# A change to a kernel

A Trainium2 kernel in raw Bass. Each change is traced through the code before it is run; then its result is given, and at the end why.

## The inputs

From the reference program:

~~~python
kernel_name = 'mk_gnn_preln_d2_gnn_r64_4edf25'
~~~

The reference program's inputs, by name, type and shape:

~~~text
x: float32 [100000, 64]
src: int32 [25000]
dst: int32 [25000]
edge_attr_32: float32 [25000, 32]
L0_gnn_W: float32 [64, 128]
L0_gnn_b: float32 [64]
L1_gnn_msg_w1: float32 [2, 96, 64]
L1_gnn_msg_b1: float32 [2, 64]
L1_gnn_msg_w2: float32 [2, 64, 64]
L1_gnn_msg_b2: float32 [2, 64]
L1_gnn_upd_w1: float32 [128, 64]
L1_gnn_upd_b1: float32 [64]
L1_gnn_upd_w2: float32 [64, 64]
L1_gnn_upd_b2: float32 [64]
~~~

## The kernel

This version passes the check below. Parts that the changes do not touch are left out, as marked.

~~~python
import concourse.bass as bass
from concourse import mybir
from collections import namedtuple
# ... lines 4 to 9 stand in the diff
def gnn_program(nc, x, src, dst, edge_attr, gnn_w, gnn_b, msg_w1, msg_b1, msg_w2, msg_b2,
                upd_w1, upd_b1, upd_w2, upd_b2, out):
    N, D = x.shape
    E = src.shape[0]
    DE = edge_attr.shape[1]
    P = 128
    G = 16
    CHUNK = P * G
    NFULL = N // CHUNK
    STEPS = NFULL + 1
    PREST = (N - NFULL * CHUNK) // G
    assert PREST * G + NFULL * CHUNK == N
    Q = 4
    T = STEPS * Q
    assert (T - Q) * P < E <= T * P
    EPAD = T * P
    TF = E // P
    EREST = E - TF * P
    H = T // 2
    UNROLL = 4
    assert STEPS % UNROLL == 1
    GD = G * D
    QD = Q * D
    NBLK = GD // P
    R1 = D + 1
    EPS = 1e-5
    SENT = 1 << 17
    x1_d = nc.dram_tensor("x1_scratch", (N + EPAD, D), FP32, kind="Internal").ap()
    agg_d = nc.dram_tensor("agg_scratch", (N + EPAD, D), FP32, kind="Internal").ap()
    ctx = ExitStack()
    with ctx:
        def sb(name, shape, dt=FP32):
            return ctx.enter_context(nc.sbuf_tensor(name, shape, dt))
        def pb(name, cols):
            return ctx.enter_context(nc.psum_tensor(name, [P, cols], FP32))
        def sem(name):
            return ctx.enter_context(nc.semaphore(name))
        def sems(name, n):
            return [sem(f"{name}{k}") for k in range(n)]
# ... lines 49 to 54 stand in the diff
        src_idx = sb("src_idx", [P, T], I32)
        end_idx = sb("end_idx", [P, T], I32)
        dst_f = sb("dst_f", [P, T])
        next_f = sb("next_f", [P, T])
        spare_f = sb("spare_f", [P, T])
        spare_i = sb("spare_i", [P, T], I32)
        dst_pair = sb("dst_pair", [P, T, 2])
        w_raw = sb("w_raw", [P, 2, P])
        w_bd = sb("w_bd", [P, 2, P])
        u1_bd = sb("u1_bd", [P, P])
        u2_bd = sb("u2_bd", [P, P])
        w1h = sb("w1h", [P, 2, P])
        w1e = sb("w1e", [P, Q, P])
# ... lines 68 to 72 left out
        b2sum = sb("b2sum", [D, P])
        b2u = sb("b2u", [1, Q, D])
# ... lines 75 to 90 stand in the diff
        stats = sb("stats", [P, 3, G + Q])
        stat = stats[:, :, 0:G]
        state = stats[:, :, G:G + Q]
        eps = sb("eps", [P, 1])
        cols = [sb(f"cols{k}", [P, Q, 2]) for k in range(2)]
# ... lines 96 to 101 left out
        hid = [sb(f"hid{k}", [P, Q * P]) for k in range(2)]
        psD = pb("psD", 512)
        psT = [pb(f"psT{k}", 512) for k in range(2)]
        psY = pb("psY", 1024)
        psE = pb("psE", 512)
        psR = pb("psR", 512)
        psH = pb("psH", 512)
# ... lines 109 to 115 stand in the diff
            with eng.Fori(1, turns + 1 - peel) as k:
                for u in range(UNROLL):
                    body(k * UNROLL + u, k, u)
            for k in range(turns + 1 - peel, turns):
                for u in range(UNROLL):
                    body(k * UNROLL + u, k, u)
            body(STEPS - 1, turns, 0)
        FILLED_ROWS = 3
        psP = [psD, psH]
        w_loaded = sem("w_loaded")
        rows_loaded = sem("rows_loaded")
        filled = sem("filled")
        pool_const = sem("pool_const")
        rows_conv = sem("rows_conv")
        idxT = sem("idxT")
# ... lines 131 to 136 stand in the diff
        agg_zeroed = sem("agg_zeroed")
        a_x = sems("a_x", UNROLL)
        a_gath = sems("a_gath", UNROLL)
        a_stored = sems("a_stored", UNROLL)
        a_scat = sems("a_scat", UNROLL)
        b_x = sems("b_x", UNROLL)
        b_agg = sems("b_agg", 2)
        b_gath = sems("b_gath", UNROLL)
        b_ea = sems("b_ea", UNROLL)
        b_scat = sems("b_scat", UNROLL)
        b_stored = sems("b_stored", UNROLL)
        def stage(prefix, names):
# ... lines 149 to 162 stand in the diff
            return t[bass.ds(i * CHUNK, CHUNK), :].rearrange("(p g) d -> p (g d)", p=P)
        def node_rest(t):
            return t[NFULL * CHUNK:N, :].rearrange("(p g) d -> p (g d)", p=PREST)
        @block.sync
        def _(sp):
            sp.wait_ge(filled, FILLED_ROWS)
            for k, (v, first) in enumerate(((src, 0), (dst, 0), (dst, 1))):
# ... lines 170 to 175 left out
                             v[first + H * P:first + full * P].rearrange("(q c) -> q c", c=P)
                             ).then_inc(rows_loaded, 16)
# ... lines 178 to 183 stand in the diff
                for half in range(2):
                    sp.dma_start(w_raw[lo:lo + D, half, lo:lo + D], gnn_w[:, half * D:(half + 1) * D]
                                 ).then_inc(w_loaded, 16)
                sp.dma_start(u1_bd[lo:lo + D, lo:lo + D], upd_w1[0:D, :]).then_inc(w_loaded, 16)
                sp.dma_start(u2_bd[lo:lo + D, lo:lo + D], upd_w2[:, :]).then_inc(w_loaded, 16)
                for layer in range(2):
                    sp.dma_start(w1h[lo:lo + D, a, layer * D:(layer + 1) * D], msg_w1[layer, 0:D, :]
                                 ).then_inc(w_loaded, 16)
                sp.dma_start(ub1c[lo:lo + D, :], upd_b1.rearrange("(f o) -> f o", o=1)).then_inc(w_loaded, 16)
                sp.dma_start(b2c[:, a:a + 1], msg_b2[a, :].rearrange("(f o) -> f o", o=1)
                             ).then_inc(w_loaded, 16)
            for q in range(Q):
                for layer in range(2):
                    sp.dma_start(w1e[q * DE:(q + 1) * DE, q, layer * D:(layer + 1) * D],
                                 msg_w1[layer, D:D + DE, :]).then_inc(w_loaded, 16)
# ... lines 199 to 206 stand in the diff
                else:
                    sp.dma_start(xin[u][:, :], node_chunk(t, i)).then_inc(landed[u], 16)
            def store_x(t, i, u, stored):
                if isinstance(i, int) and i == STEPS - 1:
                    sp.dma_start(node_rest(t), xin[u][0:PREST, :]).then_inc(stored[u], 16)
                else:
                    sp.dma_start(node_chunk(t, i), xin[u][:, :]).then_inc(stored[u], 16)
            load_x(x, 0, 0, 0, a_x)
            load_x(x, 1, 0, 1, a_x)
            per = EPAD // P
            spare = x1_d[N:N + EPAD, :].rearrange("(p g) d -> p g d", p=P)
            for g0 in range(0, per, G):
                g1 = min(per, g0 + G)
                sp.dma_start(spare[:, g0:g1, :], zeros[:, 0:(g1 - g0) * D].rearrange("p (g d) -> p g d", d=D)
                             ).then_inc(spare_zeroed, 16)
# ... lines 222 to 228 stand in the diff
                    sp.dma_start(node_rest(agg_d), zeros[0:PREST, :]).then_inc(agg_zeroed, 16)
                else:
# ... lines 231 to 239 stand in the diff
                if isinstance(i, int) and i == STEPS - 1:
                    e0 = i * Q * P
# ... lines 242 to 247 left out
                else:
                    sp.dma_start(ea[u][:, :].rearrange("p (q c) -> p q c", c=DE),
# ... lines 250 to 259 stand in the diff
                    sp.dma_start(agg[s][:, :], node_chunk(agg_d, i)).then_inc(b_agg[s], 16)
            load_x(x1_d, 0, 0, 0, b_x)
            load_agg(0, 0)
            load_x(x1_d, 1, 0, 1, b_x)
            def step_b(i, k, u):
                v = (u + 2) % UNROLL
                kv = k + (u + 2) // UNROLL
                wait(sp, b_stored[v], kv * 16)
                if not (isinstance(i, int) and i + 2 >= STEPS):
                    load_x(x1_d, i + 2 if not isinstance(i, int) or i + 2 < NFULL else STEPS - 1, kv, v, b_x)
                if not (isinstance(i, int) and i + 1 >= STEPS):
                    wait(sp, bd.p1, i)
# ... lines 272 to 285 stand in the diff
                                           in1=xv, op0=ALU.mult, op1=ALU.add).then_inc(s.xc, 1)
        def norm_square(act, s, i, centered, squared):
            act.wait_ge(s.xc, i + 1)
            wait(act, s.ss, i)
            nc.scalar.activation(squared[:, :], centered[:, :], ACT.Square, scale=D ** -0.5).then_inc(s.sq, 1)
        def norm_var(dve, s, i, squared, st):
            dve.wait_ge(s.sq, i + 1)
            nc.vector.tensor_reduce(st[:, 1, :], squared[:, :].rearrange("p (g d) -> p g d", d=D), AX.X,
                                    ALU.add).then_inc(s.ss, 1)
        def norm_std(act, s, i, st):
            act.wait_ge(s.ss, i + 1)
            nc.scalar.activation(st[:, 1, :], st[:, 1, :], ACT.Sqrt, bias=eps[:, 0:1]).then_inc(s.std, 1)
        def norm_rstd(dve, s, i, st):
            dve.wait_ge(s.std, i + 1)
            nc.vector.reciprocal(st[:, 2, :], st[:, 1, :]).then_inc(s.rstd, 1)
        def norm_relu(dve, s, i, centered, st, to, done=None):
            n = st.shape[2]
            dve.wait_ge(s.rstd, i + 1)
            nc.vector.scalar_tensor_tensor(out=to[:, :].rearrange("p (g d) -> p g d", d=D),
                                           in0=centered[:, :].rearrange("p (g d) -> p g d", d=D), scalar=0.0,
                                           in1=st[:, 2, :].unsqueeze(2).to_broadcast([P, n, D]),
                                           op0=ALU.max, op1=ALU.mult).then_inc(done or s.h, 1)
        def transposes(to, of, n, done):
            for j in range(n):
                last = nc.tensor.transpose(to[:, j * P:(j + 1) * P], of[:, j * P:(j + 1) * P], ident[:, :])
            last.then_inc(done, 1)
        def dst_columns(i, b):
            return nc.vector.tensor_copy(cols[b][:, :, :], dst_pair[:, bass.ds(i * Q, Q), :])
        def dst_rows(pe, s, i, b):
            pe.wait_ge(s.cols, i + 1)
            wait(pe, s.same, i)
            for q in range(Q):
                last = nc.tensor.transpose(psD[:, q * P:(q + 1) * P], cols[b][:, q, 0:1].to_broadcast([P, P]),
                                           ident[:, :])
            last.then_inc(s.dstb, 1)
        def dst_compare(dve, s, i, b):
            dve.wait_ge(s.dstb, i + 1)
            wait(dve, s.run_pe, Q * (i - 1))
            nc.vector.tensor_tensor(
# ... lines 325 to 342 stand in the diff
            dve.wait_ge(s.run, (i + 1) * Q)
            nc.vector.tensor_scalar(rdeg[:, 0:Q], run[b][:, :, D], by, None, op).then_inc(s.deg, 1)
            dve.wait_ge(s.deg, i + 1)
            nc.vector.reciprocal(rdeg[:, Q:2 * Q], rdeg[:, 0:Q]).then_inc(s.rdeg, 1)
            dve.wait_ge(s.rdeg, i + 1)
            nc.vector.tensor_tensor(edge_rows[:, bass.ds(i * QD, QD)].rearrange("p (q d) -> p q d", d=D),
                                    run[b][:, :, 0:D], rdeg[:, Q:2 * Q].unsqueeze(2).to_broadcast([P, Q, D]),
                                    ALU.mult).then_inc(s.rows, 1)
        @block.gpsimd
        def _(pool):
# ... lines 353 to 359 stand in the diff
                                    fill=0.0, base=1 - P, channel_multiplier=1).then_inc(pool_const, 1)
            def gather(table, j, landed):
                wait(pool, landed[j % UNROLL], 16 * Q * (j // UNROLL))
# ... lines 363 to 367 left out
            def scatter(table, j, landed, op):
                wait(pool, landed[j % UNROLL], 16 * Q * (j // UNROLL))
                for t in range(j * Q, (j + 1) * Q):
                    nc.gpsimd.indirect_dma_start(
                        out=table, out_offset=bass.IndirectOffsetOnAxis(ap=end_idx[:, t:t + 1], axis=0),
                        in_=edge_rows[:, t * D:(t + 1) * D], in_offset=None, compute_op=op
                    ).then_inc(landed[j % UNROLL], 16)
            pool.wait_ge(idx_ready, 2)
# ... lines 376 to 384 stand in the diff
                pool.wait_ge(a_scat[u], 16 * Q * ((STEPS - 1 - u) // UNROLL + 1))
            for j in range(STEPS):
                gather(x1_d[:, :], j, b_gath)
# ... lines 388 to 394 stand in the diff
                nc.vector.memset(rows_i[k][:, :], pad).then_inc(filled, 1)
            for t, v in fills:
                nc.vector.memset(t[:], v).then_inc(filled, 1)
# ... lines 398 to 407 stand in the diff
            nc.vector.tensor_copy(src_idx[:, :], psH[:, 0:T]).then_inc(idx_ready, 1)
            dve.wait_ge(idxT, 2)
            nc.vector.tensor_copy(dst_f[:, :], psE[:, 0:T]).then_inc(prep, 1)
            nc.vector.tensor_copy(dst_pair[:, :, 0], psE[:, 0:T]).then_inc(prep, 1)
            dve.wait_ge(idxT, 3)
            nc.vector.tensor_copy(next_f[:, :], psR[:, 0:T]).then_inc(prep, 1)
            nc.vector.memset(dst_pair[:, 0:1, 1], -1.0).then_inc(prep, 1)
            dve.wait_ge(prep, 6)
            nc.vector.tensor_scalar(dst_pair[:, 1:T, 1], dst_f[:, 0:T - 1], sel[:, 0:1], sel[:, 1:2],
                                    ALU.mult, ALU.add).then_inc(prep, 1)
            dve.wait_ge(prep, 7)
            nc.vector.tensor_tensor(next_f[:, :], next_f[:, :], dst_f[:, :], ALU.not_equal).then_inc(prep, 1)
            nc.vector.tensor_tensor(dst_f[:, :], dst_f[:, :], spare_f[:, :], ALU.subtract).then_inc(prep, 1)
            dve.wait_ge(prep, 9)
# ... lines 422 to 432 stand in the diff
            nc.vector.tensor_copy(w2t[:, :], psT[1][0:D, 0:P]).then_inc(w_prep, 1)
            dve.wait_ge(w_pe, 2)
            nc.vector.tensor_copy(w2u[:, :], psY[:, 0:D]).then_inc(w_prep, 1)
            nc.vector.tensor_copy(b2u[:, :, :], psY[0:1, D:2 * D].unsqueeze(1).to_broadcast([1, Q, D])
                                  ).then_inc(w_prep, 1)
            def edge_view(i):
# ... lines 439 to 529 stand in the diff
                nc.scalar.copy(eaT[b][:, :], psE[:, QD:QD + P]).then_inc(be.eaT, 1)
                act.wait_ge(be.hid_pe, i + 1)
                wait(act, be.w, i - 1)
                nc.scalar.activation(hid[b][:, :], psH[:, :], ACT.Relu, bias=b1c[:, 0:1]).then_inc(be.hid, 1)
                act.wait_ge(be.w, i + 1)
# ... lines 535 to 547 stand in the diff
                    nc.scalar.activation(hid[half][:, :], psP[half][:, :], ACT.Relu, bias=ub1c[:, 0:1]
                                         ).then_inc((bd.r0, bd.r1)[half], 1)
# ... lines 550 to 556 stand in the diff
                    last = nc.tensor.transpose(to[:, a * H:(a + 1) * H], rows_f[k][:, a * P:(a + 1) * P],
                                               ident[0:H, 0:H])
                last.then_inc(idxT, 1)
            pe.wait_ge(w_loaded, 16 * W_DMAS)
# ... lines 561 to 612 stand in the diff
                    nc.tensor.matmul(psH[:, a * QD:(a + 1) * QD], w1h[:, a, :], hTe[b][:, :], start=a == 0,
                                     stop=False)
                pe.wait_ge(be.eaT, i + 1)
                for q in range(Q):
                    at = ((q % 2) * 2 + q // 2) * P
                    last = nc.tensor.matmul(psH[:, at:at + P], w1e[:, q, :], eaT[b][:, :], start=False,
# ... lines 619 to 623 left out
                for q in range(Q):
                    at = ((q % 2) * 2 + q // 2) * P
                    last = nc.tensor.matmul(psY[:, q * D:(q + 1) * D], hid[b][:, at:at + P], w2u[:, :],
# ... lines 627 to 630 left out
            def step_bd(i, k, u):
# ... lines 632 to 634 left out
                for half in range(2):
                    pe.wait_ge((bd.hT0, bd.hT1)[half], i + 1)
                    wait(pe, (bd.r0, bd.r1)[half], i)
                    nc.tensor.matmul(psP[half][:, :], u1_bd[:, :], hT[b][:, half * 512:(half + 1) * 512],
                                     start=True, stop=False)
                    for j in range(4):
                        at = half * 512 + j * P
# ... lines 642 to 648 stand in the diff
def kernel(**inputs):
    import numpy as _np
# ... lines 651 to 664 left out
~~~

## The check

Each version is built for the chip and then run in the instruction-level simulator with its race detector on. The run must end, and the outputs must be finite and agree with the reference within bounds. A version can fail by a data race, a semaphore race, a deadlock, NaN or inf, wrong values, a read of memory that it has not written, or a refusal by the build. The simulator fills memory that was never written with NaN and refuses most reads of bytes that still belong to an earlier tile.

## Change 1, to the kernel above

~~~diff
--- before.py
+++ after.py
@@ -4,6 +4,7 @@
 from contextlib import ExitStack
 FP32 = mybir.dt.float32
 I32 = mybir.dt.int32
+BF16 = mybir.dt.bfloat16
 ALU = mybir.AluOpType
 ACT = mybir.ActivationFunctionType
 AX = mybir.AxisListType
@@ -49,6 +50,7 @@
         ident = sb("ident", [P, P])
         zeros = sb("zeros", [P, GD])
         ones = sb("ones", [1, P])
+        ones3 = sb("ones3", [3, P], BF16)
         sel = sb("sel", [P, 2])
         rows_i = [sb(f"rows_i{k}", [H, 2 * P], I32) for k in range(3)]
         rows_f = [sb(f"rows_f{k}", [H, 2 * P]) for k in range(3)]
@@ -75,16 +77,23 @@
         b1c = sb("b1c", [P, 1])
         ub1c = sb("ub1c", [P, 1])
         brow = sb("brow", [1, 2, D])
-        gb = sb("gb", [1, NBLK, D])
-        ub2 = sb("ub2", [1, NBLK, D])
+        left = sb("left", [1, 2, D])
+        parts = sb("parts", [1, 2, 3, NBLK, D], BF16)
+        bias3 = sb("bias3", [3, 2, NBLK * D], BF16)
+        first_f = sb("first_f", [1, STEPS + 1])
+        bound_i = sb("bound_i", [1, STEPS], I32)
+        bound_f = sb("bound_f", [1, STEPS])
+        less = sb("less", [1, STEPS, STEPS])
+        need_f = sb("need_f", [1, 2, STEPS])
+        need = sb("need", [1, 2, STEPS], I32)
         edge_rows = sb("edge_rows", [P, T * D])
         xin = [sb(f"xin{k}", [P, GD]) for k in range(UNROLL)]
         agg = [sb(f"agg{k}", [P, GD]) for k in range(2)]
-        xc = sb("xc", [P, GD])
+        xc = [sb(f"xc{k}", [P, GD]) for k in range(2)]
         sq = sb("sq", [P, GD])
         h = [sb(f"h{k}", [P, GD]) for k in range(2)]
         hT = [sb(f"hT{k}", [P, GD]) for k in range(2)]
-        xce = sb("xce", [P, QD])
+        xce = [sb(f"xce{k}", [P, QD]) for k in range(2)]
         sqe = sb("sqe", [P, QD])
         he = [sb(f"he{k}", [P, QD]) for k in range(2)]
         hTe = [sb(f"hTe{k}", [P, QD]) for k in range(2)]
@@ -109,7 +118,9 @@
         def wait(eng, s, value):
             if not isinstance(value, int) or value > 0:
                 eng.wait_ge(s, value)
-        def steps(eng, body, peel=1):
+        def real(i):
+            return not isinstance(i, int) or 0 <= i < STEPS
+        def steps(eng, body, peel=2):
             turns = STEPS // UNROLL
             for u in range(UNROLL):
                 body(u, 0, u)
@@ -131,6 +142,12 @@
         prep = sem("prep")
         w_prep = sem("w_prep")
         w_pe = sem("w_pe")
+        bias_loaded = sem("bias_loaded")
+        bias_split = sem("bias_split")
+        bias_moved = sem("bias_moved")
+        need_ready = sem("need_ready")
+        x1_landed = sem("x1_landed")
+        agg_landed = sem("agg_landed")
         run_filled = sem("run_filled")
         idx_ready = sem("idx_ready")
         spare_zeroed = sem("spare_zeroed")
@@ -149,14 +166,14 @@
             return namedtuple(prefix, names)(*(sem(f"{prefix}_{n}") for n in names))
         LN = ["sum", "xc", "sq", "ss", "std", "rstd", "h"]
         SEG = ["cols", "dstb", "same", "msg", "run_pe", "run", "deg", "rdeg", "rows"]
-        ad = stage("ad", LN + ["tr0", "tr1", "hT0", "hT1", "y0", "y1", "x1"])
+        ad = stage("ad", LN + ["tr0", "tr1", "hT0", "hT1", "y0", "y1", "x1_0", "x1"])
         ae = stage("ae", LN + SEG + ["tr", "hT", "w"])
         bd = stage("bd", LN + ["tr0", "tr1", "hT0", "hT1", "p0", "p1", "r0", "r1", "y0", "y1", "out"])
         be = stage("be", LN + SEG + ["tr", "hT", "eatr", "eaT", "hid_pe", "hid", "w"])
-        fills = [(zeros, 0.0), (w_raw, 0.0), (u1_bd, 0.0), (u2_bd, 0.0), (w1h, 0.0), (w1e, 0.0), (ones, 1.0), (eps, EPS)]
+        fills = [(zeros, 0.0), (w_raw, 0.0), (u1_bd, 0.0), (u2_bd, 0.0), (w1h, 0.0), (w1e, 0.0), (ones, 1.0), (eps, EPS), (ones3, 1.0)]
         FILLED_ALL = FILLED_ROWS + len(fills)
         RUN_FILLED = 3
-        W_DMAS = 2 * (2 + 2 + 2 + 2) + 2 * Q + 5
+        W_DMAS = 2 * (2 + 2 + 2 + 2) + 2 * Q + 3
         SPARE_DMAS = -(-(EPAD // P) // G)
         block = ctx.enter_context(nc.Block())
         def node_chunk(t, i):
@@ -178,6 +195,13 @@
                 sp.dma_start(rows_i[k][full - H:full - H + 1, P:P + rest],
                              v[first + full * P:first + n].rearrange("(q c) -> q c", q=1)
                              ).then_inc(rows_loaded, 16)
+            sp.dma_start(brow[:, 0, :], gnn_b.rearrange("(o f) -> o f", o=1)).then_inc(bias_loaded, 16)
+            sp.dma_start(brow[:, 1, :], upd_b2.rearrange("(o f) -> o f", o=1)).then_inc(bias_loaded, 16)
+            sp.wait_ge(bias_split, 8)
+            for n in range(2):
+                for part in range(3):
+                    sp.dma_start(bias3[part:part + 1, n, :], parts[0:1, n, part, :, :].rearrange("p a d -> p (a d)")
+                                 ).then_inc(bias_moved, 16)
             sp.wait_ge(filled, FILLED_ALL)
             for a in range(2):
                 lo = a * D
@@ -199,8 +223,6 @@
             sp.dma_start(w2[:, :], msg_w2.rearrange("l f o -> (l f) o")).then_inc(w_loaded, 16)
             sp.dma_start(u1b[:, :], upd_w1[D:2 * D, :]).then_inc(w_loaded, 16)
             sp.dma_start(b1c[:, :], msg_b1.rearrange("l (f o) -> (l f) o", o=1)).then_inc(w_loaded, 16)
-            sp.dma_start(brow[:, 0, :], gnn_b.rearrange("(o f) -> o f", o=1)).then_inc(w_loaded, 16)
-            sp.dma_start(brow[:, 1, :], upd_b2.rearrange("(o f) -> o f", o=1)).then_inc(w_loaded, 16)
             def load_x(t, i, k, u, landed):
                 if isinstance(i, int) and i == STEPS - 1:
                     sp.dma_start(xin[u][0:PREST, :], node_rest(t)).then_inc(landed[u], 16)
@@ -222,7 +244,9 @@
             def step_a(i, k, u):
                 v = (u + 2) % UNROLL
                 kv = k + (u + 2) // UNROLL
-                wait(sp, a_stored[v], kv * 16)
+                if kv if isinstance(kv, int) else True:
+                    sp.wait_ge(a_stored[v], kv * 16)
+                    sp.sem_inc(x1_landed, 1)
                 if not (isinstance(i, int) and i + 2 >= STEPS):
                     load_x(x, i + 2 if not isinstance(i, int) or i + 2 < NFULL else STEPS - 1, kv, v, a_x)
                 if isinstance(i, int) and i == STEPS - 1:
@@ -231,9 +255,11 @@
                     sp.dma_start(node_chunk(agg_d, i), zeros[:, :]).then_inc(agg_zeroed, 16)
                 sp.wait_ge(ad.x1, i + 1)
                 store_x(x1_d, i, u, a_stored)
-            steps(sp, step_a, peel=2)
+            steps(sp, step_a)
+            for i in (STEPS - 2, STEPS - 1):
+                sp.wait_ge(a_stored[i % UNROLL], 16 * (i // UNROLL + 1))
+                sp.sem_inc(x1_landed, 1)
             for u in range(UNROLL):
-                sp.wait_ge(a_stored[u], 16 * ((STEPS - 1 - u) // UNROLL + 1))
                 sp.wait_ge(a_scat[u], 16 * Q * ((STEPS - 1 - u) // UNROLL + 1))
             def step_ea(i, k, u):
                 wait(sp, be.eatr, i - UNROLL + 1)
@@ -250,10 +276,8 @@
                                  edge_attr[bass.ds(i * (Q * P), Q * P), :].rearrange("(q p) c -> p q c", p=P)
                                  ).then_inc(b_ea[u], 16)
             steps(sp, step_ea)
-            sp.wait_ge(agg_zeroed, 16 * STEPS)
-            for u in range(UNROLL):
-                sp.wait_ge(b_scat[u], 16 * Q * ((STEPS - 1 - u) // UNROLL + 1))
             def load_agg(i, s):
+                sp.wait_ge(agg_landed, sp.value_load(need[0:1, 1, bass.ds(i, 1)], min_val=1, max_val=STEPS))
                 if isinstance(i, int) and i == STEPS - 1:
                     sp.dma_start(agg[s][0:PREST, :], node_rest(agg_d)).then_inc(b_agg[s], 16)
                 else:
@@ -272,14 +296,14 @@
                     load_agg(i + 1 if not isinstance(i, int) or i + 1 < NFULL else STEPS - 1, (u + 1) % 2)
                 sp.wait_ge(bd.out, i + 1)
                 store_x(out, i, u, b_stored)
-            steps(sp, step_b, peel=2)
+            steps(sp, step_b)
             for u in range(UNROLL):
                 sp.wait_ge(b_stored[u], 16 * ((STEPS - 1 - u) // UNROLL + 1))
         def norm_sum(s, xv, st):
             nc.vector.tensor_reduce(st[:, 0, :], xv, AX.X, ALU.add).then_inc(s.sum, 1)
-        def norm_center(dve, s, i, xv, st, centered, free=None):
+        def norm_center(dve, s, i, xv, st, centered):
             n = xv.shape[1]
-            wait(dve, free or s.h, i)
+            wait(dve, s.h, i - 1)
             dve.wait_ge(s.sum, i + 1)
             nc.vector.scalar_tensor_tensor(out=centered[:, :].rearrange("p (g d) -> p g d", d=D),
                                            in0=st[:, 0, :].unsqueeze(2).to_broadcast([P, n, D]), scalar=-1.0 / D,
@@ -325,18 +349,18 @@
                 same[b][:, :, :, :],
                 psD[:, :].rearrange("p (q o e) -> p q o e", q=Q, o=1).to_broadcast([P, Q, 2, P]),
                 cols[b][:, :, :].unsqueeze(3).to_broadcast([P, Q, 2, P]), ALU.is_equal).then_inc(s.same, 1)
-        def dst_sums(pe, s, i, b):
+        def dst_sums(pe, s, i, b, tiles=range(Q)):
             pe.wait_ge(s.same, i + 1)
             pe.wait_ge(s.msg, i + 1)
-            for q in range(Q):
+            for q in tiles:
                 to = psR[:, q * R1:(q + 1) * R1]
                 before = run[b][:, q - 1, :] if q else run[1 - b][:, Q - 1, :]
                 wait(pe, s.run, i * Q + q)
                 nc.tensor.matmul(to, same[b][:, q, 0, :], msg[b][:, q, :], start=True, stop=False)
                 nc.tensor.matmul(to, same[b][:, q, 1, :], before, start=False, stop=True).then_inc(s.run_pe, 1)
-        def dst_sums_out(act, s, i, b):
+        def dst_sums_out(act, s, i, b, tiles):
             wait(act, s.rows, i - 1)
-            for q in range(Q):
+            for q in tiles:
                 act.wait_ge(s.run_pe, i * Q + q + 1)
                 nc.scalar.copy(run[b][:, q, :], psR[:, q * R1:(q + 1) * R1]).then_inc(s.run, 1)
         def dst_rows_out(dve, s, i, b, op, by):
@@ -353,7 +377,8 @@
             nc.gpsimd.memset(ident[:, :], 1.0).then_inc(pool_const, 1)
             nc.gpsimd.memset(sel[:, :], 1.0).then_inc(pool_const, 1)
             nc.gpsimd.iota(spare_i[:, :], [[P, T]], base=N, channel_multiplier=1).then_inc(pool_const, 1)
-            pool.wait_ge(pool_const, 3)
+            nc.gpsimd.iota(bound_i[:, :], [[CHUNK, STEPS]], base=0, channel_multiplier=0).then_inc(pool_const, 1)
+            pool.wait_ge(pool_const, 4)
             nc.gpsimd.affine_select(out=ident[:, :], in_=ident[:, :], pattern=[[-1, P]], compare_op=ALU.is_equal,
                                     fill=0.0, base=0, channel_multiplier=1).then_inc(pool_const, 1)
             nc.gpsimd.affine_select(out=sel[:, 0:1], in_=sel[:, 0:1], pattern=[[0, 1]], compare_op=ALU.is_equal,
@@ -376,9 +401,12 @@
             for j in range(STEPS):
                 gather(x[:, :], j, a_gath)
             pool.wait_ge(spare_zeroed, 16 * SPARE_DMAS)
-            for u in range(UNROLL):
-                pool.wait_ge(a_stored[u], 16 * ((STEPS - 1 - u) // UNROLL + 1))
+            pool.wait_ge(need_ready, 9)
             for j in range(STEPS):
+                if j % UNROLL == 0:
+                    last = min(j + UNROLL, STEPS) - 1
+                    pool.wait_ge(x1_landed, pool.value_load(need[0:1, 0, last:last + 1], min_val=1, max_val=STEPS))
+                    nc.gpsimd.nop(nofuse=True)
                 pool.wait_ge(ae.rows, j + 1)
                 scatter(x1_d[:, :], j, a_scat, ALU.add)
             for u in range(UNROLL):
@@ -388,7 +416,13 @@
             pool.wait_ge(agg_zeroed, 16 * STEPS)
             for j in range(STEPS):
                 pool.wait_ge(be.rows, j + 1)
+                if j >= UNROLL:
+                    pool.wait_ge(b_scat[j % UNROLL], 16 * Q * (j // UNROLL))
+                    pool.sem_inc(agg_landed, 1)
                 scatter(agg_d[:, :], j, b_scat, ALU.bypass)
+            for j in range(STEPS - UNROLL, STEPS):
+                pool.wait_ge(b_scat[j % UNROLL], 16 * Q * (j // UNROLL + 1))
+                pool.sem_inc(agg_landed, 1)
         @block.vector
         def _(dve):
             for k, pad in enumerate((0, SENT, SENT)):
@@ -398,10 +432,20 @@
             nc.vector.memset(run[1][:, :, :], 0.0).then_inc(run_filled, 1)
             for k in range(2):
                 nc.vector.memset(msg[k][:, :, D:R1], 1.0).then_inc(run_filled, 1)
+            dve.wait_ge(bias_loaded, 32)
+            for part in range(3):
+                dve.wait_ge(bias_split, [0, 3, 6][part]) if part else None
+                nc.vector.tensor_copy(parts[:, :, part, :, :],
+                                      (left if part else brow)[:, :, :].unsqueeze(2).to_broadcast([1, 2, NBLK, D])
+                                      ).then_inc(bias_split, 1)
+                if part < 2:
+                    dve.wait_ge(bias_split, [1, 4][part])
+                    nc.vector.tensor_tensor(left[:, :, :], (left if part else brow)[:, :, :],
+                                            parts[:, :, part, 0, :], ALU.subtract).then_inc(bias_split, 2)
             dve.wait_ge(rows_loaded, 16 * 9)
             for k in range(3):
                 nc.vector.tensor_copy(rows_f[k][:, :], rows_i[k][:, :]).then_inc(rows_conv, 1)
-            dve.wait_ge(pool_const, 5)
+            dve.wait_ge(pool_const, 6)
             nc.vector.tensor_copy(spare_f[:, :], spare_i[:, :]).then_inc(prep, 1)
             nc.vector.tensor_scalar(sel[:, 1:2], sel[:, 0:1], 1.0, None, ALU.subtract).then_inc(prep, 1)
             dve.wait_ge(idxT, 1)
@@ -422,11 +466,28 @@
             nc.vector.tensor_tensor(dst_f[:, :], dst_f[:, :], next_f[:, :], ALU.mult).then_inc(prep, 1)
             dve.wait_ge(prep, 10)
             nc.vector.tensor_tensor(end_idx[:, :], dst_f[:, :], spare_f[:, :], ALU.add).then_inc(idx_ready, 1)
+            nc.vector.tensor_copy(first_f[:, 0:STEPS], dst_pair[0:1, 0:T:Q, 0]).then_inc(need_ready, 1)
+            nc.vector.memset(first_f[:, STEPS:STEPS + 1], SENT).then_inc(need_ready, 1)
+            nc.vector.tensor_copy(bound_f[:, :], bound_i[:, :]).then_inc(need_ready, 1)
+            dve.wait_ge(need_ready, 3)
+            nc.vector.tensor_tensor(less[:, :, :], bound_f[:, :].unsqueeze(1).to_broadcast([1, STEPS, STEPS]),
+                                    first_f[:, 1:STEPS + 1].unsqueeze(2).to_broadcast([1, STEPS, STEPS]),
+                                    ALU.is_le).then_inc(need_ready, 1)
+            dve.wait_ge(need_ready, 4)
+            nc.vector.tensor_reduce(need_f[:, 0, :], less[:, :, :], AX.X, ALU.add).then_inc(need_ready, 1)
+            nc.vector.tensor_scalar(bound_f[:, :], bound_f[:, :], float(CHUNK), None, ALU.add
+                                    ).then_inc(need_ready, 1)
+            dve.wait_ge(need_ready, 6)
+            nc.vector.tensor_tensor(less[:, :, :], first_f[:, 0:STEPS].unsqueeze(1).to_broadcast([1, STEPS, STEPS]),
+                                    bound_f[:, :].unsqueeze(2).to_broadcast([1, STEPS, STEPS]),
+                                    ALU.is_lt).then_inc(need_ready, 1)
+            dve.wait_ge(need_ready, 7)
+            nc.vector.tensor_reduce(need_f[:, 1, :], less[:, :, :], AX.X, ALU.add).then_inc(need_ready, 1)
+            dve.wait_ge(need_ready, 8)
+            nc.vector.tensor_scalar(need[:, :, :], need_f[:, :, :], 1.0, None, ALU.max).then_inc(need_ready, 1)
             dve.wait_ge(w_loaded, 16 * W_DMAS)
             nc.vector.tensor_tensor(b2sum[:, :], b2c[:, 0:1].to_broadcast([D, P]), b2c[:, 1:2].to_broadcast([D, P]),
                                     ALU.add).then_inc(w_prep, 1)
-            nc.vector.tensor_copy(gb[:, :, :], brow[:, 0:1, :].to_broadcast([1, NBLK, D])).then_inc(w_prep, 1)
-            nc.vector.tensor_copy(ub2[:, :, :], brow[:, 1:2, :].to_broadcast([1, NBLK, D])).then_inc(w_prep, 1)
             dve.wait_ge(w_pe, 1)
             nc.vector.tensor_copy(w_bd[:, :, :], psT[0][:, 0:2 * P].rearrange("p (a c) -> p a c", a=2)
                                   ).then_inc(w_prep, 1)
@@ -439,91 +500,146 @@
                 return edge_rows[:, bass.ds(i * QD, QD)].rearrange("p (q d) -> p q d", d=D)
             def node_view(u):
                 return xin[u][:, :].rearrange("p (g d) -> p g d", d=D)
-            def finish_a(i, u):
-                dve.wait_ge(ad.y1, i + 1)
-                nc.vector.tensor_tensor(xin[u][:, :], psY[:, :], xin[u][:, :], ALU.add).then_inc(ad.x1, 1)
-                dst_rows_out(dve, ae, i, u % 2, ALU.max, 1.0)
+            def sums_a(i, k, u):
+                if real(i):
+                    dve.wait_ge(a_x[u], 16 * (k + 1))
+                    norm_sum(ad, node_view(u), stat)
+                    dve.wait_ge(a_gath[u], 16 * Q * (k + 1))
+                    norm_sum(ae, edge_view(i), state)
+            def center_a(i, u):
+                if real(i):
+                    norm_center(dve, ad, i, node_view(u), stat, xc[u % 2])
+                    norm_center(dve, ae, i, edge_view(i), state, xce[u % 2])
+            def columns(s, i, b):
+                if real(i):
+                    dst_columns(i, b).then_inc(s.cols, 1)
+            columns(ae, 0, 0)
+            sums_a(0, 0, 0)
+            center_a(0, 0)
+            sums_a(1, 0, 1)
             def step_a(i, k, u):
                 b = u % 2
-                dst_columns(i, b).then_inc(ae.cols, 1)
-                dve.wait_ge(a_x[u], 16 * (k + 1))
-                norm_sum(ad, node_view(u), stat)
-                dve.wait_ge(a_gath[u], 16 * Q * (k + 1))
-                norm_sum(ae, edge_view(i), state)
-                norm_center(dve, ad, i, node_view(u), stat, xc)
-                norm_center(dve, ae, i, edge_view(i), state, xce)
                 norm_var(dve, ad, i, sq, stat)
                 norm_var(dve, ae, i, sqe, state)
+                center_a(i + 1, (u + 1) % UNROLL)
                 dst_compare(dve, ae, i, b)
+                columns(ae, i + 1, 1 - b)
                 norm_rstd(dve, ae, i, stats)
                 wait(dve, ad.tr1, i - 1)
-                norm_relu(dve, ae, i, xc, stat, h[b], ad.h)
+                norm_relu(dve, ae, i, xc[b], stat, h[b], ad.h)
                 wait(dve, ae.tr, i - 1)
-                norm_relu(dve, ae, i, xce, state, he[b])
-                if not isinstance(i, int) or i:
-                    finish_a(i - 1, (u - 1) % UNROLL)
+                norm_relu(dve, ae, i, xce[b], state, he[b])
+                sums_a(i + 2, k + (u + 2) // UNROLL, (u + 2) % UNROLL)
+                if real(i - 2):
+                    dst_rows_out(dve, ae, i - 2, b, ALU.max, 1.0)
             steps(dve, step_a)
-            finish_a(STEPS - 1, 0)
+            dst_rows_out(dve, ae, STEPS - 2, 1, ALU.max, 1.0)
+            dst_rows_out(dve, ae, STEPS - 1, 0, ALU.max, 1.0)
+            def sums_be(i, k, u):
+                if real(i):
+                    dve.wait_ge(b_gath[u], 16 * Q * (k + 1))
+                    norm_sum(be, edge_view(i), state)
+            def center_be(i, b):
+                if real(i):
+                    norm_center(dve, be, i, edge_view(i), state, xce[b])
+            columns(be, 0, 0)
+            sums_be(0, 0, 0)
+            center_be(0, 0)
+            sums_be(1, 0, 1)
             def step_be(i, k, u):
                 b = u % 2
-                dst_columns(i, b).then_inc(be.cols, 1)
-                dve.wait_ge(b_gath[u], 16 * Q * (k + 1))
-                norm_sum(be, edge_view(i), state)
-                norm_center(dve, be, i, edge_view(i), state, xce)
+                norm_var(dve, be, i, sqe, state)
+                center_be(i + 1, 1 - b)
+                norm_rstd(dve, be, i, state)
                 dst_compare(dve, be, i, b)
-                norm_var(dve, be, i, sqe, state)
-                norm_rstd(dve, be, i, state)
+                columns(be, i + 1, 1 - b)
                 wait(dve, be.tr, i - 1)
-                norm_relu(dve, be, i, xce, state, he[b])
-                if not isinstance(i, int) or i:
-                    dst_rows_out(dve, be, i - 1, 1 - b, ALU.add, 1e-8)
+                norm_relu(dve, be, i, xce[b], state, he[b])
+                sums_be(i + 2, k + (u + 2) // UNROLL, (u + 2) % UNROLL)
+                if real(i - 2):
+                    dst_rows_out(dve, be, i - 2, b, ALU.add, 1e-8)
             steps(dve, step_be)
+            dst_rows_out(dve, be, STEPS - 2, 1, ALU.add, 1e-8)
             dst_rows_out(dve, be, STEPS - 1, 0, ALU.add, 1e-8)
-            def finish_b(i, u):
-                dve.wait_ge(bd.y1, i + 1)
-                nc.vector.tensor_tensor(xin[u][:, :], psY[:, :], xin[u][:, :], ALU.add).then_inc(bd.out, 1)
+            def sums_bd(i, k, u):
+                if real(i):
+                    dve.wait_ge(b_x[u], 16 * (k + 1))
+                    norm_sum(bd, node_view(u), stat)
+            def center_bd(i, u):
+                if real(i):
+                    norm_center(dve, bd, i, node_view(u), stat, xc[u % 2])
+            def finish_bd(i, u):
+                if real(i):
+                    dve.wait_ge(bd.y1, i + 1)
+                    nc.vector.tensor_tensor(xin[u][:, :], psY[:, :], xin[u][:, :], ALU.add).then_inc(bd.out, 1)
+            sums_bd(0, 0, 0)
+            center_bd(0, 0)
+            sums_bd(1, 0, 1)
             def step_bd(i, k, u):
-                dve.wait_ge(b_x[u], 16 * (k + 1))
-                norm_sum(bd, node_view(u), stat)
-                norm_center(dve, bd, i, node_view(u), stat, xc)
-                if not isinstance(i, int) or i:
-                    finish_b(i - 1, (u - 1) % UNROLL)
                 norm_var(dve, bd, i, sq, stat)
+                center_bd(i + 1, (u + 1) % UNROLL)
                 norm_rstd(dve, bd, i, stat)
                 wait(dve, bd.tr1, i - 1)
-                norm_relu(dve, bd, i, xc, stat, h[u % 2])
+                norm_relu(dve, bd, i, xc[u % 2], stat, h[u % 2])
+                sums_bd(i + 2, k + (u + 2) // UNROLL, (u + 2) % UNROLL)
+                finish_bd(i - 1, (u - 1) % UNROLL)
             steps(dve, step_bd)
-            finish_b(STEPS - 1, 0)
+            finish_bd(STEPS - 1, 0)
         @block.scalar
         def _(act):
-            def transposed_out(s, i, b):
-                for half in range(2):
-                    act.wait_ge((s.tr0, s.tr1)[half], i + 1)
-                    nc.scalar.copy(hT[b][:, half * 512:(half + 1) * 512], psT[half][:, :]
-                                   ).then_inc((s.hT0, s.hT1)[half], 1)
-            def step_a(i, k, u):
-                b = u % 2
-                norm_square(act, ad, i, xc, sq)
-                norm_square(act, ae, i, xce, sqe)
-                act.wait_ge(ad.ss, i + 1)
-                norm_std(act, ae, i, stats)
-                wait(act, ad.y1, i - 1)
-                transposed_out(ad, i, b)
-                act.wait_ge(ae.tr, i + 1)
-                wait(act, ae.w, i - 1)
-                nc.scalar.copy(hTe[b][:, :], psE[:, 0:QD]).then_inc(ae.hT, 1)
+            def node_square(s, i, b):
+                if real(i):
+                    norm_square(act, s, i, xc[b], sq)
+            def edge_square(s, i, b):
+                if real(i):
+                    norm_square(act, s, i, xce[b], sqe)
+            def transposed_out(s, i, b, half):
+                act.wait_ge((s.tr0, s.tr1)[half], i + 1)
+                nc.scalar.copy(hT[b][:, half * 512:(half + 1) * 512], psT[half][:, :]
+                               ).then_inc((s.hT0, s.hT1)[half], 1)
+            def x1_out(i, u, half):
+                if real(i):
+                    act.wait_ge((ad.y0, ad.y1)[half], i + 1)
+                    nc.scalar.copy(xin[u][:, half * 512:(half + 1) * 512], psY[:, half * 512:(half + 1) * 512]
+                                   ).then_inc((ad.x1_0, ad.x1)[half], 1)
+            def msg_a(i, b):
                 act.wait_ge(ae.w, i + 1)
                 wait(act, ae.run_pe, Q * (i - 1))
                 if isinstance(i, int) and i < 2:
                     act.wait_ge(run_filled, RUN_FILLED)
                 nc.scalar.copy(msg[b][:, :, 0:D], psH[:, 0:QD].rearrange("p (q d) -> p q d", d=D)
                                ).then_inc(ae.msg, 1)
-                dst_sums_out(act, ae, i, b)
+            node_square(ad, 0, 0)
+            edge_square(ae, 0, 0)
+            def step_a(i, k, u):
+                b = u % 2
+                act.wait_ge(ad.ss, i + 1)
+                norm_std(act, ae, i, stats)
+                node_square(ad, i + 1, 1 - b)
+                edge_square(ae, i + 1, 1 - b)
+                if real(i - 1):
+                    dst_sums_out(act, ae, i - 1, 1 - b, range(0, 2))
+                    x1_out(i - 1, (u - 1) % UNROLL, 0)
+                    dst_sums_out(act, ae, i - 1, 1 - b, range(2, Q))
+                    x1_out(i - 1, (u - 1) % UNROLL, 1)
+                wait(act, ad.y1, i - 1)
+                transposed_out(ad, i, b, 0)
+                act.wait_ge(ae.tr, i + 1)
+                wait(act, ae.w, i - 1)
+                nc.scalar.copy(hTe[b][:, :], psE[:, 0:QD]).then_inc(ae.hT, 1)
+                transposed_out(ad, i, b, 1)
+                msg_a(i, b)
             steps(act, step_a)
+            dst_sums_out(act, ae, STEPS - 1, 0, range(Q))
+            for half in range(2):
+                x1_out(STEPS - 1, 0, half)
+            edge_square(be, 0, 0)
             def step_be(i, k, u):
                 b = u % 2
-                norm_square(act, be, i, xce, sqe)
                 norm_std(act, be, i, state)
+                edge_square(be, i + 1, 1 - b)
+                if real(i - 1):
+                    dst_sums_out(act, be, i - 1, 1 - b, range(Q))
                 act.wait_ge(be.eatr, i + 1)
                 wait(act, be.hid_pe, i - 1)
                 nc.scalar.copy(hTe[b][:, :], psE[:, 0:QD]).then_inc(be.hT, 1)
@@ -535,13 +651,16 @@
                 wait(act, be.run_pe, Q * (i - 1))
                 nc.scalar.copy(msg[b][:, :, 0:D], psY[:, 0:QD].rearrange("p (q d) -> p q d", d=D)
                                ).then_inc(be.msg, 1)
-                dst_sums_out(act, be, i, b)
             steps(act, step_be)
+            dst_sums_out(act, be, STEPS - 1, 0, range(Q))
+            node_square(bd, 0, 0)
             def step_bd(i, k, u):
-                norm_square(act, bd, i, xc, sq)
+                b = u % 2
                 norm_std(act, bd, i, stat)
+                node_square(bd, i + 1, 1 - b)
                 wait(act, bd.p1, i - 1)
-                transposed_out(bd, i, u % 2)
+                for half in range(2):
+                    transposed_out(bd, i, b, half)
                 for half in range(2):
                     act.wait_ge((bd.p0, bd.p1)[half], i + 1)
                     wait(act, (bd.y0, bd.y1)[half], i)
@@ -550,7 +669,7 @@
             steps(act, step_bd)
         @block.tensor
         def _(pe):
-            pe.wait_ge(pool_const, 4)
+            pe.wait_ge(pool_const, 6)
             for k, to in enumerate((psH, psE, psR)):
                 pe.wait_ge(rows_conv, k + 1)
                 for a in range(2):
@@ -561,52 +680,58 @@
             for half in range(2):
                 nc.tensor.transpose(psT[0][:, half * P:(half + 1) * P], w_raw[:, half, :], ident[:, :])
             nc.tensor.transpose(psT[1][0:D, 0:P], w2[:, :], ident[:, :]).then_inc(w_pe, 1)
-            pe.wait_ge(w_prep, 5)
+            pe.wait_ge(w_prep, 3)
             nc.tensor.matmul(psY[:, 0:D], w2t[:, :], u1b[:, :], start=True, stop=True)
             nc.tensor.matmul(psY[:, D:2 * D], b2sum[:, :], u1b[:, :], start=True, stop=True).then_inc(w_pe, 1)
-            pe.wait_ge(w_prep, 7)
+            pe.wait_ge(w_prep, 5)
             pe.wait_ge(idx_ready, 2)
             def norm_transposes(s, i, b):
                 pe.wait_ge(s.h, i + 1)
                 for half in range(2):
                     wait(pe, (s.hT0, s.hT1)[half], i)
                     transposes(psT[half], h[b][:, half * 512:(half + 1) * 512], 4, (s.tr0, s.tr1)[half])
-            def by_nodes(s, i, sources, weights, bias, ready, done, read):
-                for half in range(2):
-                    wait(pe, read, i)
-                    nc.tensor.matmul(psY[:, half * 512:(half + 1) * 512], ones[0:1, :],
-                                     bias[0:1, :, :], start=True, stop=False)
-                    pe.wait_ge(ready[half], i + 1)
-                    for j in range(4):
-                        last = nc.tensor.matmul(psY[:, half * 512 + j * P:half * 512 + (j + 1) * P],
-                                                sources[half][:, j * P:(j + 1) * P], weights,
-                                                start=False, stop=j == 3)
-                    last.then_inc(done[half], 1)
+            def by_nodes(s, i, half, source, weights, bias, ready, done, read, add=None):
+                to = psY[:, half * 512:(half + 1) * 512]
+                wait(pe, read, i)
+                nc.tensor.matmul(to, ones3[:, :], bias3[:, bias, :], start=True, stop=False)
+                if add is not None:
+                    nc.tensor.matmul(to, ident[:, :], add[:, half * 512:(half + 1) * 512], start=False, stop=False)
+                pe.wait_ge(ready, i + 1)
+                for j in range(4):
+                    last = nc.tensor.matmul(to[:, j * P:(j + 1) * P], source[:, j * P:(j + 1) * P], weights,
+                                            start=False, stop=j == 3)
+                last.then_inc(done, 1)
+            pe.wait_ge(bias_moved, 16 * 6)
+            dst_rows(pe, ae, 0, 0)
             def step_a(i, k, u):
                 b = u % 2
-                dst_rows(pe, ae, i, b)
                 norm_transposes(ad, i, b)
                 pe.wait_ge(ae.h, i + 1)
                 wait(pe, ae.hT, i)
                 transposes(psE[:, 0:QD], he[b], 2, ae.tr)
-                by_nodes(ad, i, (hT[b][:, 0:512], hT[b][:, 512:1024]), w_bd[:, 0, :], gb, (ad.hT0, ad.hT1),
-                         (ad.y0, ad.y1), ad.x1)
+                if real(i + 1):
+                    dst_rows(pe, ae, i + 1, 1 - b)
                 pe.wait_ge(ae.hT, i + 1)
                 wait(pe, ae.msg, i)
                 for j in range(2):
                     last = nc.tensor.matmul(psH[:, j * P:(j + 1) * P], hTe[b][:, j * P:(j + 1) * P],
                                             w_bd[:, 1, :], start=True, stop=True)
                 last.then_inc(ae.w, 1)
-                dst_sums(pe, ae, i, b)
+                for half in range(2):
+                    by_nodes(ad, i, half, hT[b][:, half * 512:(half + 1) * 512], w_bd[:, 0, :], 0,
+                             (ad.hT0, ad.hT1)[half], (ad.y0, ad.y1)[half], (ad.x1_0, ad.x1)[half], xin[u])
+                    dst_sums(pe, ae, i, b, range(2 * half, 2 * half + 2))
             steps(pe, step_a)
+            dst_rows(pe, be, 0, 0)
             def step_be(i, k, u):
                 b = u % 2
-                dst_rows(pe, be, i, b)
                 pe.wait_ge(be.h, i + 1)
                 wait(pe, be.eaT, i)
                 transposes(psE[:, 0:QD], he[b], 2, be.tr)
                 pe.wait_ge(b_ea[u], 16 * (k + 1) if not (isinstance(i, int) and i == STEPS - 1) else 16 * (k + 2))
                 transposes(psE[:, QD:QD + P], ea[u], 1, be.eatr)
+                if real(i + 1):
+                    dst_rows(pe, be, i + 1, 1 - b)
                 pe.wait_ge(be.hT, i + 1)
                 wait(pe, be.hid, i)
                 for a in range(2):
@@ -642,7 +767,9 @@
                         last = nc.tensor.matmul(psP[half][:, j * P:(j + 1) * P], agg[b][:, at:at + P],
                                                 ident[:, :], start=False, stop=j == 3)
                     last.then_inc((bd.p0, bd.p1)[half], 1)
-                by_nodes(bd, i, hid, u2_bd[:, :], ub2, (bd.r0, bd.r1), (bd.y0, bd.y1), bd.out)
+                for half in range(2):
+                    by_nodes(bd, i, half, hid[half], u2_bd[:, :], 1, (bd.r0, bd.r1)[half],
+                             (bd.y0, bd.y1)[half], bd.out)
             steps(pe, step_bd)
 _INS = ['x', 'src', 'dst', 'edge_attr_32', 'L0_gnn_W', 'L0_gnn_b', 'L1_gnn_msg_w1', 'L1_gnn_msg_b1',
         'L1_gnn_msg_w2', 'L1_gnn_msg_b2', 'L1_gnn_upd_w1', 'L1_gnn_upd_b1', 'L1_gnn_upd_w2', 'L1_gnn_upd_b2']
~~~

### Trace

1. Hunks in order.
- BF16 name; `ones3` [3,128] bf16. `gb`/`ub2` go; `left`, `parts` [1,2,3,NBLK,D], `bias3` [3,2,NBLK*D], and the `first_f`, `bound_i`, `bound_f`, `less`, `need_f`, `need` tiles arrive. `xc` and `xce` get two slots.
- `real(i)`; `steps` peels two turns by default.
- New semaphores `bias_loaded`, `bias_split`, `bias_moved`, `need_ready`, `x1_landed`, `agg_landed`; `ad` gains `x1_0`; `fills` gains `ones3`; W_DMAS ends in 3.
- SP: two `brow` DMAs early, a wait on `bias_split`, six DMAs into `bias3`; `x1_landed` increments; `load_agg` waits on a loaded value.
- `norm_center` waits on h at i-1; `dst_sums` and `dst_sums_out` take tile ranges.
- Pool: a `bound_i` iota; scatter waits driven by `need`.
- DVE: bias split in three parts, `need` computation, steps pipelined two ahead.
- ACT: squares one step ahead; `x1_out` copies psY to `xin`.
- PE: `by_nodes` per half with the 3-row bias and an identity add of `xin`; `dst_rows` one step ahead.

2. Pool constants. Before the first wait there are the ident memset, the sel memset, the `spare_i` iota and now the `bound_i` iota, which gives 4, matching `pool.wait_ge(pool_const, 4)`. The two affine_selects bring it to 6. DVE and PE both wait for 6. DVE therefore sees `bound_i` before `bound_f` is copied, so this count agrees.

3. W_DMAS. Two `brow` DMAs leave the `w_loaded` group and 5 becomes 3, the remaining tail being w2, u1b and b1c. `w_prep`: b2sum gives 1, and with the two bias copies gone, w_bd and w2t give 3, matching `pe.wait_ge(w_prep, 3)`. Then w2u and b2u give 5, matching the second wait. These are consistent.

4. Bias load. SP issues two `brow` DMAs of 16 each on `bias_loaded`; DVE waits for 32, the full total, so both have landed. `brow` is written only by those DMAs. The DVE reads are ordered.

5. Bias split on DVE, run by hand.
- part 0: no wait; copy brow into parts with `.then_inc(bias_split, 1)` gives 1. Wait 1; subtract into `left`, `.then_inc(bias_split, 2)` gives 3.
- part 1: wait 3; copy from left, giving 4. Wait 4; subtract, giving 6.
- part 2: wait 6; copy, giving 7. `if part < 2` is false, so no subtract.

The DVE's own waits 1, 3, 4 and 6 are all met, and each read of `left` or `parts` follows its writer's increment. `parts[:, :, part, 0, :]` is [1,2,D], the shape of `left`. The final value is 1+2+1+2+1 = 7.

6. Who needs that count? SP runs `sp.wait_ge(bias_split, 8)`. Is there an eighth increment? The semaphore is new in this diff, and every line that names it is printed: the declaration, the SP wait and this DVE loop. The left-out parts are not touched by the change, so they cannot name it. Nothing clears and reuses it either. The value stops at 7 and SP never passes the wait. Counting the subtracts as one each would give only 5 and would make the DVE hang at its wait for 6, so no reading reaches 8.

7. What stops with SP? After that wait come the six `bias3` DMAs, all `w_loaded` DMAs, `load_x(x, 0, ...)`, the spare zeroing and everything else SP does.
- DVE passes `rows_loaded` (those DMAs were issued earlier in SP order), computes the indices and `need`, then stops at `dve.wait_ge(w_loaded, 16 * W_DMAS)`.
- PE stops at its own `w_loaded` wait after the index transposes.
- Pool issues the `a_gath` gathers as far as their slot waits allow, then stops at `spare_zeroed`.
- ACT stops at `s.xc`.

No engine can free another: a hang at the start, on every schedule.

8. Could a refusal come before? `ones3` and `bias3` are both bf16, K = 3, 512 columns, one bank of psY, fp32 into PSUM; legal. The identity add uses fp32 ident with fp32 `xin`. The split writes bf16 by copy, without accumulation. Its subtract mixes fp32 and bf16 inputs and runs in fp32 inside. The Trainium skill's overview gives compute semaphores an increment of 1, and the split uses 2; it does not say that a builder refuses 2, so a refusal stays a small chance.

Space: with D = 64, the larger additions are 4 KiB for xc, 1 KiB for xce, 6 KiB for `parts`, 2 KiB for `bias3`, and `less` of STEPS² × 4 bytes. H ≤ 128 keeps T ≤ 256 and STEPS ≤ 61, so `less` is under 15 KiB; `gb` and `ub2` return 4 KiB. `edge_rows` is at most about 61 KiB, xin 16, and the other printed node tiles tens of KiB. No overflow shows.

9. Could a race appear before the hang? The active work is fills, row loads, conversion, index preparation, gathers and the split. `need_ready` counts: three starting ops reach 3, less 4, reduce and bound add 6, less again 7, reduce 8, max 9. The bound add shares the wait for 4 with the first reduce but touches `bound_f`, whose reader had finished by 4. The second compare waits for 6, so the reduce has read `less`. The Pool waits for 9. No race shows here.

10. Later places, briefly. `x1_out` on ACT overwrites `xin` after y of that half, and PE's identity read precedes that increment. The first half's `x1_0` gates psY reuse on PE. SP reads `need` only after `a_scat`, which follows the Pool's `need_ready` wait. None of these places is reached before the hang.

11. Weighing. The fault certain on every schedule is the count 7 against the wait for 8: SP never proceeds, and the other engines wait on its DMAs. A build refusal of the increment by 2 is the only earlier rival, and a weak one. The forecast is a deadlock.

Verdict before the run: it deadlocks (chance of passing: 3 in 100).

### Result

The version deadlocked.

~~~text
DeadlockException: Deadlock detected!
simulate(): machine quiescent with 33 timeline(s) still parked — deadlock:
  core 0 I-1260: parked on SemWait { wait: SyncWait { sync_type: semaphore, id: 117, ant_name: Some("spare_zeroed"), wait_mode: sem_ge_imm, wait_value: Some(208), wait_reg: None }, receive_overhead_ns: 8 }
  core 0 I-3570: parked on SemWait { wait: SyncWait { sync_type: semaphore, id: 100, ant_name: Some("w_loaded"), wait_mode: sem_ge_imm, wait_value: Some(432), wait_reg: None }, receive_overhead_ns: 7 }
  core 0 I-4707: parked on SemWait { wait: SyncWait { sync_type: semaphore, id: 158, ant_name: Some("ad_xc"), wait_mode: sem_ge_imm, wait_value: Some(1), wait_reg: None }, receive_overhead_ns: 8 }
[cut]
~~~

## Trying a fix

Step 6 found this: `sp.wait_ge(bias_split, 8)` meets a total of 7. SP stays there, so `w_loaded` never reaches 432 and `spare_zeroed` never reaches 208, and `ad_xc` gets no increment. The repair must make SP's wait equal the split's full count, 7.

~~~diff
--- before.py
+++ after.py
@@ -198,5 +198,5 @@
             sp.dma_start(brow[:, 0, :], gnn_b.rearrange("(o f) -> o f", o=1)).then_inc(bias_loaded, 16)
             sp.dma_start(brow[:, 1, :], upd_b2.rearrange("(o f) -> o f", o=1)).then_inc(bias_loaded, 16)
-            sp.wait_ge(bias_split, 8)
+            sp.wait_ge(bias_split, 7)
             for n in range(2):
                 for part in range(3):
~~~

The third copy into `parts` brings `bias_split` to 7 and waits for the earlier subtracts, so SP passes only after all three parts are written. The six moves then give `bias_moved` its 96, and the weight loads follow. No space or other count changes. The risk is a second fault in the newly reached pipelines, such as a `need` bound or the early squares; the printed counts agree there, so a pass is likely. Chance of passing: 92 in 100.

The patched version failed with a data race.

~~~text
RaceCondition: Single-core race (core 0)
WRITE(stats) without proper synchronization with prior op READ(stats) which is DVE instruction #53, but this WRITE is only synchronized with DVE instructions through #52.
Prior Instruction I-3583 : DVE TensorScalarPtr wait:S[ad_sum]>=1 out=[dt.float32@xc0_set:[[1024, 128], [1, 1024]]] in=[dt.float32@stats_set:[[60, 128], [1, 16], [0, 64]], -0.015625, dt.float32@xin0_set:[[1024, 128], [1, 1024]]] op0=AluOpType.mult reverse0=False op1=AluOpType.add reverse1=False apply_transpose=False is_tensor_scalar_addr=False is_scalar_tensor_tensor=True is_tensor_tensor_scan=False negate_second_output=False  update:S[ad_xc]++1
Current Instruction I-3587 : DVE TensorReduce wait:S[a_x1]>=16 out=[dt.float32@stats_set:[[60, 128], [1, 16]]] in=[dt.float32@xin1_set:[[1024, 128], [64, 16], [1, 64]]] op=AluOpType.add axis=AxisListType.X  update:S[ad_sum]++1
~~~

### A second try, on top of the first

The first fault is gone, since SP now passes its `bias_split` wait; a fault that it hid shows. In DVE's prologue I-3583 is the centering of step 0 and reads `stats`, and I-3587 is `norm_sum` of step 1 and rewrites its row 0. DVE has waited on the sums only, so it is ordered through #52 and not behind #53. The change moved `sums_a(1, 0, 1)` there. In the loop the wait on `rstd` covers this. The prologues need waits on `xc`; `be` and `bd` have the same slip. A second fault lies in `step_bd`: `sums_bd(i + 2, ...)` needs a load that SP issues only after `bd.out` reaches i, while `finish_bd(i - 1, ...)` stands behind it. That is a cycle from i = 1, so the finish must come first.

~~~diff
--- before.py
+++ after.py
@@ -517,4 +517,6 @@
             sums_a(0, 0, 0)
             center_a(0, 0)
+            dve.wait_ge(ad.xc, 1)
+            dve.wait_ge(ae.xc, 1)
             sums_a(1, 0, 1)
             def step_a(i, k, u):
@@ -546,4 +548,5 @@
             sums_be(0, 0, 0)
             center_be(0, 0)
+            dve.wait_ge(be.xc, 1)
             sums_be(1, 0, 1)
             def step_be(i, k, u):
@@ -575,4 +578,5 @@
             sums_bd(0, 0, 0)
             center_bd(0, 0)
+            dve.wait_ge(bd.xc, 1)
             sums_bd(1, 0, 1)
             def step_bd(i, k, u):
@@ -582,6 +586,6 @@
                 wait(dve, bd.tr1, i - 1)
                 norm_relu(dve, bd, i, xc[u % 2], stat, h[u % 2])
+                finish_bd(i - 1, (u - 1) % UNROLL)
                 sums_bd(i + 2, k + (u + 2) // UNROLL, (u + 2) % UNROLL)
-                finish_bd(i - 1, (u - 1) % UNROLL)
             steps(dve, step_bd)
             finish_bd(STEPS - 1, 0)
~~~

Each prologue now sums step 1 only after the centering of step 0 has completed, and the new waits are on increments already issued. In `step_bd`, `bd.out` reaches i before DVE asks for chunk i + 2, and the finish needs only PE and ACT work of step i - 1. No space or total changes. The remaining risk is a further hidden race, above all between scatters into `x1_d` or `agg_d` and transfers of other chunks, which rest on `need`. Chance of passing: 73 in 100.

The patched version passed the check.

The run confirms that the program ends without a race and with right values; the patched version was not run on a chip. The patch cures the faults and keeps the lookahead, giving up a DVE overlap in the prologues and, in `step_bd`, placing the sums of chunk i + 2 behind the finish of i - 1. The swap in `step_bd` was not tested alone. The forecast's "needs only PE and ACT work of step i - 1" is too narrow: `y1` also rests on DVE's `norm_relu` and on the loaded `agg`.

## Why change 1 failed

Three rules decide the case, all read from the code and the runs.

A wait above the sum of all increments never passes. `bias_split` is new in the change, so no earlier wait was at stake. At 7 the third copy, and with it every write of `parts`, has completed. A chip running this program would hang as well (not run).

Under the check, a DVE write over bytes that an earlier DVE instruction reads, by an instruction that does not read those bytes itself, needs a wait that covers the reader or an explicit drain between the two. Before the change each `norm_sum` came in its own step, behind the previous step's `norm_relu`, whose wait on `rstd` covered the earlier centering. The prologues sum step 1 before any such wait.

An engine must not wait for a load that is issued only after its own later work. Before the change `step_bd` asked for chunk i and then finished i - 1; the load of chunk i needed only `bd.out` at i - 2. The change asks for chunk i + 2, whose load needs `bd.out` at i. This last fault is read from the code; no run showed it.

The trace in hindsight. Steps 5 and 6 decided the first result: they summed the increments to 7 and set that against the wait for 8. One side remark in step 6 is false. It says increments of one "would give only 5 and would make the DVE hang at its wait for 6". With one each, the first copy and subtract reach 2, so the DVE would hang earlier, at its wait for 3, and 5 would never be reached. The finding does not rest on it.

The result settles step 8's doubt about the increment of 2: the build accepted it, and the patched version keeps it.

Step 9 looked for races only in the work before the hang, and step 10 glanced at a few later places. Neither followed the prologues of the DVE pipelines, where the second run found the race on `stats`, nor the order of sums and finish in `step_bd`. Once the first fault was certain, the code behind it still needed the same reading before a repair could pass.

To carry over. When a change adds a semaphore with unequal increments, some of them under a condition, sum all of them over the unrolled loop and compare the total with every wait on it, on other engines too. When it also pipelines a loop further ahead, check the prologue for waits that only the loop body supplies, and check that each load asked for earlier does not depend on work that now comes later.
